# A change to a kernel

A Trainium2 kernel in Tile for eight cores. Each change is traced through the code before it is run; then its result is given, and at the end why.

## The inputs

From the reference program:

~~~python
kernel_name = 'mk_xattn_ffn_d1_seqx_r8_160c64'
~~~

The reference program's inputs, by name, type and shape, before any split over the cores:

~~~text
x: bfloat16 [4, 256, 256]
ctx_1024: bfloat16 [4, 256, 128]
L0_xattn_Wq: bfloat16 [128, 128]
L0_xattn_bq: bfloat16 [128]
L0_xattn_Wk: bfloat16 [128, 128]
L0_xattn_bk: bfloat16 [128]
L0_ffn_gate_w: bfloat16 [8, 256]
L0_ffn_w_gate: bfloat16 [8, 128, 256]
L0_ffn_w_up: bfloat16 [8, 128, 256]
L0_ffn_w_down: bfloat16 [8, 256, 128]
L0_ffn_sh_gate: bfloat16 [256, 256]
L0_ffn_sh_up: bfloat16 [256, 256]
L0_ffn_sh_down: bfloat16 [256, 256]
L0_ffn_se_gate_w: bfloat16 [1, 256]
~~~

## The kernel

This version passes the check below.

~~~python
import ml_dtypes
import numpy as np
import concourse.bass as bass
import concourse.tile as tile
from concourse import mybir
from concourse.libnrt import PhysicalAddress, get_dma_mask_from_physical, logical_to_physical_core_id
F32 = mybir.dt.float32
BF16 = mybir.dt.bfloat16
FP16 = mybir.dt.float16
ALU = mybir.AluOpType
ACTF = mybir.ActivationFunctionType
AX = mybir.AxisListType
ENG = mybir.EngineType
EPS = 1e-5
N_RANKS = 8
R8 = ("core_a", "core_b", "hbm")
def input_shard_spec():
    return {
        "x": (("core_a", "core_b"), "hbm", None),
        "ctx_1024": (("core_a", "core_b"), None, None),
        "L0_ffn_w_gate": (R8, None, None),
        "L0_ffn_w_up": (R8, None, None),
        "L0_ffn_w_down": (R8, None, None),
        "L0_ffn_sh_gate": (R8, None),
        "L0_ffn_sh_up": (R8, None),
        "L0_ffn_sh_down": (R8, None),
    }
def rank_phys(arm, r):
    return logical_to_physical_core_id(arm.logical - arm.logical % 8 + r)
def kernel(tc, ins, outs):
    nc = tc.nc
    with (
        tc.sbuf_pool(name="sb", bufs=1) as sb,
        tc.psum_pool(name="ps", bufs=1) as psp,
        tc.manual_schedule(),
    ):
        body(tc, nc, sb, psp, ins, outs[0])
def split_bf16(v):
    hi = float(np.float32(v).astype(ml_dtypes.bfloat16))
    lo = float(np.float32(v - hi).astype(ml_dtypes.bfloat16))
    return hi, lo
def body(tc, nc, sb, psp, ins, out):
    def sbt(name, shape, dt=BF16):
        return sb.tile(shape, dt, name=name, tag=name)
    def pst(bank, shape, dt=F32):
        return psp.tile(shape, dt, name=f"ps{bank}", tag=f"ps{bank}")
    PE, V, A, G, S = nc.tensor, nc.vector, nc.scalar, nc.gpsimd, nc.sync
    mm = PE.matmul
    wq_sb = sbt("wq_sb", [128, 128])
    wk_sb = sbt("wk_sb", [128, 128])
    ctx_sb = sbt("ctx_sb", [128, 2, 128])
    x_sb = sbt("x_sb", [128, 256])
    wg_sb = sbt("wg_sb", [128, 256])
    wu_sb = sbt("wu_sb", [128, 256])
    wd_sb = sbt("wd_sb", [128, 2, 128])
    ws_sb = sbt("ws_sb", [96, 256])
    bq_sb = sbt("bq_sb", [128, 1])
    gw_sb = sbt("gw_sb", [9, 256])
    S.dma_start(out=wq_sb[:], in_=ins["L0_xattn_Wq"][:])
    S.dma_start(out=wk_sb[:], in_=ins["L0_xattn_Wk"][:])
    S.dma_start(out=wg_sb[:], in_=ins["L0_ffn_w_gate"][:].rearrange("e h c -> (e h) c"))
    S.dma_start(out=x_sb[:], in_=ins["x"][:].rearrange("b l d -> (b l) d"))
    S.dma_start(out=wu_sb[:], in_=ins["L0_ffn_w_up"][:].rearrange("e h c -> (e h) c"))
    S.dma_start(out=gw_sb[0:8, :], in_=ins["L0_ffn_gate_w"][:])
    S.dma_start(out=wd_sb[:], in_=ins["L0_ffn_w_down"][:].rearrange("e (j p) h -> p (e j) h", p=128))
    A.preload_act_table(ACTF.Exp)
    ident = sbt("ident", [128, 128])
    junk = sbt("junk", [128, 128])
    jmat = sbt("jmat", [128, 2, 258])
    mhalf = sbt("mhalf", [128, 1], F32)
    mask = sbt("mask", [128, 9], F32)
    epsc = sbt("epsc", [128, 2])
    e_hi, e_lo = split_bf16((256 * EPS) ** 0.5)
    V.memset(junk[:], 0.0)
    V.memset(ident[:], 0.0)
    V.memset(jmat[:], -1.0 / 256)
    V.memset(jmat[:, :, 256:257], 1.0 / 256)
    V.memset(mhalf[:], -0.5)
    V.memset(mask[:, 8:9], 1.0)
    V.memset(epsc[:, 0:1], e_hi)
    V.memset(epsc[:, 1:2], e_lo)
    G.dma_start(out=ctx_sb[:], in_=ins["ctx_1024"][:].rearrange("b (p j) c -> p (b j) c", j=2))
    G.dma_start(out=bq_sb[:], in_=ins["L0_xattn_bq"][:].unsqueeze(1))
    G.affine_select(
        out=ident[:], in_=ident[:], compare_op=ALU.not_equal, fill=1.0, base=0,
        pattern=[[-1, 128]], channel_multiplier=1,
    )
    G.dma_start(out=ws_sb[0:32, :], in_=ins["L0_ffn_sh_gate"][:])
    G.dma_start(out=ws_sb[32:64, :], in_=ins["L0_ffn_sh_up"][:])
    G.dma_start(out=ws_sb[64:96, :], in_=ins["L0_ffn_sh_down"][:])
    G.dma_start(out=gw_sb[8:9, :], in_=ins["L0_ffn_se_gate_w"][:])
    for k in range(2):
        G.affine_select(
            out=jmat[:, k, 0:256], in_=jmat[:, k, 0:256], compare_op=ALU.not_equal,
            fill=1.0 - 1.0 / 256, base=k, pattern=[[-1, 256]], channel_multiplier=2,
        )
    mg = sbt("mg", [128, 2, 128])
    mu = sbt("mu", [128, 2, 128])
    ms = sbt("ms", [128, 2, 96])
    md = sbt("md", [128, 2, 128])
    wgT = sbt("wgT", [128, 8, 2, 128])
    wuT = sbt("wuT", [128, 8, 2, 128])
    wsT = sbt("wsT", [128, 8, 2, 96])
    wdT = sbt("wdT", [128, 8, 2, 128])
    every = sbt("every", [128, N_RANKS, 256])
    mine = sbt("mine", [128, 256])
    def flat(t):
        return t[:].rearrange("p r a b -> p r (a b)")
    def odd_even(t, k):
        return t[:].rearrange("p (c j) -> p j c", j=2)[:, k, :]
    with tc.collective(
        replica_groups=[list(range(N_RANKS))],
        shared_outs=[wgT[:], wuT[:], wsT[:], wdT[:], every[:]], sems=5,
    ) as cc:
        s_g, s_u, s_s, s_d, s_y = cc.sems
        def share(dst, src, sem):
            inc = cc.remote_dma_broadcast_einops(
                flat(dst), src[:].rearrange("p a b -> p (a b)"), remote_sem=sem, repeat="R p f -> S p R f")
            cc.wait_inc(sem, inc, acquire=[dst[:]])
        ps_j = pst(5, [128, 128])
        def warm(n):
            for _ in range(n):
                mm(ps_j[:], junk[:], junk[:], start=True, stop=True)
        warm(21)
        ps_a = pst(1, [128, 128])
        mm(ps_a[:], wq_sb[:], wk_sb[:], start=True, stop=True)
        a_hi = sbt("a_hi", [128, 128])
        a_lo = sbt("a_lo", [128, 128])
        A.copy(out=a_hi[:], in_=ps_a[:])
        ctxT = sbt("ctxT", [128, 256])
        ps_ct = [pst(0, [128, 128], BF16), pst(6, [128, 128], BF16)]
        for k in range(2):
            PE.transpose(ps_ct[k][:], ctx_sb[:, k, :], ident[:])
        for k in range(2):
            A.copy(out=ctxT[:, 128 * k:128 * k + 128], in_=ps_ct[k][:])
        V.tensor_tensor(out=a_lo[:], in0=ps_a[:], in1=a_hi[:], op=ALU.subtract)
        st1 = sbt("st1", [128, 6], F32)
        mv1 = sbt("mv1", [128, 2], F32)
        ve1 = sbt("ve1", [128, 1], F32)
        rstd1 = sbt("rstd1", [128, 1], F32)
        V.bn_stats(out=st1[:], in_=x_sb[:])
        V.bn_aggr(out=mv1[:], in_=st1[:])
        V.tensor_scalar(out=ve1[:], in0=mv1[:, 1:2], scalar1=EPS, scalar2=None, op0=ALU.add)
        u_hi = sbt("u_hi", [128, 2, 128])
        u_lo = sbt("u_lo", [128, 2, 128])
        ps_u = [pst(2, [128, 128]), pst(3, [128, 128])]
        ps_w = pst(4, [128, 2, 128], BF16)
        for c in range(2):
            PE.transpose(ps_w[:, c, :], wg_sb[:, c * 128:(c + 1) * 128], ident[:])
        for k in range(2):
            mm(ps_u[k][:], wk_sb[:], bq_sb[:].to_broadcast([128, 128]), start=True, stop=False)
        A.copy(out=mg[:], in_=ps_w[:])
        share(wgT, mg, s_g)
        for k in range(2):
            mm(ps_u[k][:], a_hi[:], ctxT[:, 128 * k:128 * k + 128], start=False, stop=False)
            mm(ps_u[k][:], a_lo[:], ctxT[:, 128 * k:128 * k + 128], start=False, stop=True)
        for k in range(2):
            A.copy(out=u_hi[:, k, :], in_=ps_u[k][:])
        for k in range(2):
            V.tensor_tensor(out=u_lo[:, k, :], in0=ps_u[k][:], in1=u_hi[:, k, :], op=ALU.subtract)
        G.tensor_tensor(out=rstd1[:], in0=ve1[:], in1=mhalf[:], op=ALU.pow)
        ps_x = pst(6, [128, 2, 128], BF16)
        for k in range(2):
            PE.transpose(ps_x[:, k, :], odd_even(x_sb, k), ident[:])
        xT = sbt("xT", [128, 2, 128])
        V.tensor_copy(out=xT[:], in_=ps_x[:])
        ps_e = [pst(0, [128, 256]), pst(1, [128, 256])]
        ps_wu = pst(5, [128, 2, 128], BF16)
        def turn_up(c):
            PE.transpose(ps_wu[:, c, :], wu_sb[:, c * 128:(c + 1) * 128], ident[:])
        mm(ps_e[0][:], u_hi[:, 0, :], ctxT[:], start=True, stop=False)
        turn_up(0)
        mm(ps_e[0][:], u_lo[:, 0, :], ctxT[:], start=False, stop=True)
        turn_up(1)
        mm(ps_e[1][:], u_hi[:, 1, :], ctxT[:], start=True, stop=False)
        mm(ps_e[1][:], u_lo[:, 1, :], ctxT[:], start=False, stop=True)
        A.copy(out=mu[:], in_=ps_wu[:])
        share(wuT, mu, s_u)
        ps_wd = pst(4, [128, 2, 224], BF16)
        for c in range(2):
            PE.transpose(ps_wd[:, c, 128:224], ws_sb[:, c * 128:(c + 1) * 128], ident[0:96, 0:96])
        for j in range(2):
            PE.transpose(ps_wd[:, j, 0:128], wd_sb[:, j, :], ident[:])
        ps_g = pst(7, [128, 2, 16], BF16)
        for k in range(2):
            PE.transpose(ps_g[:, k, 0:9], odd_even(gw_sb, k), ident[0:9, 0:9])
        pe = sbt("pe", [128, 2, 256], FP16)
        pb = sbt("pb", [128, 2, 256], FP16)
        nmax = sbt("nmax", [128, 2], F32)
        ssum = sbt("ssum", [128, 2], F32)
        rsum = sbt("rsum", [128, 2], F32)
        for k in range(2):
            V.tensor_reduce(out=nmax[:, k:k + 1], in_=ps_e[k][:], axis=AX.X, op=ALU.max, negate=True)
        for k in range(2):
            A.activation(pe[:, k, :], ps_e[k][:], ACTF.Exp, bias=nmax[:, k:k + 1], accum_out=ssum[:, k:k + 1])
        A.preload_act_table(ACTF.Silu)
        xh = sbt("xh", [128, 256])
        gwT = sbt("gwT", [128, 2, 9])
        V.tensor_copy(out=ms[:], in_=ps_wd[:, :, 128:224])
        share(wsT, ms, s_s)
        V.tensor_scalar(out=xh[:], in0=x_sb[:], scalar1=mv1[:, 0:1], scalar2=rstd1[:], op0=ALU.subtract, op1=ALU.mult)
        ps_y = pst(6, [128, 258])
        for k in range(2):
            mm(ps_y[:, 256:257], ident[:], epsc[:, k:k + 1], start=k == 0, stop=k == 1)
        for m in range(2):
            mm(ps_y[:, 0:256], xT[:, m, :], jmat[:, m, 0:256], start=m == 0, stop=False)
        ps_xh = pst(5, [128, 2, 128], BF16)
        for k in range(2):
            PE.transpose(ps_xh[:, k, :], odd_even(xh, k), ident[:])
        ps_gc = pst(7, [128, 2, 9])
        ps_xt = [pst(0, [128, 128]), pst(1, [128, 128])]
        gw_hi = sbt("gw_hi", [128, 2, 9])
        gw_lo = sbt("gw_lo", [128, 2, 9])
        xhT = sbt("xhT", [128, 2, 128])
        def inverse(k):
            V.reciprocal(out=rsum[:, k:k + 1], in_=ssum[:, k:k + 1])
        def normalise(k):
            V.tensor_scalar(out=pb[:, k, :], in0=pe[:, k, :], scalar1=rsum[:, k:k + 1], scalar2=None, op0=ALU.mult)
        inverse(0)
        V.tensor_scalar(out=gwT[:], in0=ps_g[:, :, 0:9], scalar1=0.5, scalar2=None, op0=ALU.mult)
        for k in range(2):
            for m in range(2):
                mm(ps_gc[:, k, :], jmat[:, m, 0:256].rearrange("p (c j) -> p j c", j=2)[:, k, :], gwT[:, m, :], start=m == 0, stop=m == 1)
        for m in range(2):
            s = slice(128 * m, 128 * m + 128)
            for k in range(2):
                mm(ps_xt[m][:], jmat[:, k, s], xT[:, k, :], start=k == 0, stop=False)
        normalise(0)
        inverse(1)
        normalise(1)
        V.tensor_copy(out=gw_hi[:], in_=ps_gc[:])
        rstd1x2 = sbt("rstd1x2", [128, 1], F32)
        V.tensor_scalar(out=rstd1x2[:], in0=rstd1[:], scalar1=2.0, scalar2=None, op0=ALU.mult)
        V.tensor_tensor(out=gw_lo[:], in0=ps_gc[:], in1=gw_hi[:], op=ALU.subtract)
        V.tensor_copy(out=xhT[:], in_=ps_xh[:])
        ptc = sbt("ptc", [128, 2, 258])
        ps_p = [pst(2, [128, 258]), pst(3, [128, 258])]
        for n in range(2):
            mm(ps_p[n][:, 0:257], pb[:, 0, n * 128:(n + 1) * 128], jmat[:, 0, 0:257], start=True, stop=False)
        for n in range(2):
            mm(ps_p[n][:, 0:257], pb[:, 1, n * 128:(n + 1) * 128], jmat[:, 1, 0:257], start=False, stop=True)
        ps_g2 = pst(7, [128, 2, 2, 9])
        for n in range(2):
            for m in range(2):
                mm(ps_g2[:, 0, n, :], pb[:, m, n * 128:(n + 1) * 128], gw_hi[:, m, :], start=m == 0, stop=False)
                mm(ps_g2[:, 0, n, :], pb[:, m, n * 128:(n + 1) * 128], gw_lo[:, m, :], start=False, stop=m == 1)
        i = 0
        for n in range(2):
            for g in (gw_hi, gw_lo):
                mm(ps_g2[:, 1, 0, :], xT[:, n, :], g[:, n, :], start=i == 0, stop=i == 3)
                i += 1
        V.tensor_copy(out=ptc[:, 0, 0:257], in_=ps_p[0][:, 0:257])
        A.copy(out=ptc[:, 1, 0:128], in_=ps_p[1][:, 0:128])
        A.copy(out=ptc[:, 1, 128:257], in_=ps_p[1][:, 128:257])
        A.copy(out=md[:], in_=ps_wd[:, :, 0:128])
        share(wdT, md, s_d)
        rt_hi = sbt("rt_hi", [128, 2, 9])
        rt_lo = sbt("rt_lo", [128, 2, 9])
        s0 = sbt("s0", [128, 9], F32)
        s0x2 = sbt("s0x2", [128, 8], F32)
        V.tensor_copy(out=rt_hi[:], in_=ps_g2[:, 0])
        V.tensor_copy(out=s0[:], in_=ps_g2[:, 1, 0, :])
        V.tensor_tensor(out=rt_lo[:], in0=ps_g2[:, 0], in1=rt_hi[:], op=ALU.subtract)
        V.tensor_scalar(out=s0x2[:], in0=s0[:, 0:8], scalar1=2.0, scalar2=None, op0=ALU.mult)
        x1T = sbt("x1T", [128, 2, 128])
        for m in range(2):
            s = slice(128 * m, 128 * m + 128)
            for n in range(2):
                mm(ps_xt[m][:], ptc[:, n, s], xhT[:, n, :], start=False, stop=n == 1)
            (A.copy if m == 0 else V.tensor_copy)(out=x1T[:, m, :], in_=ps_xt[m][:])
            if m == 0:
                for n in range(2):
                    mm(ps_y[:, 0:256], xhT[:, n, :], ptc[:, n, 0:256], start=False, stop=n == 1)
        sq = sbt("sq", [128, 258])
        ve2 = sbt("ve2", [128, 1], F32)
        rstd2 = sbt("rstd2", [128, 1], F32)
        y_sb = sbt("y_sb", [128, 256])
        A.activation(sq[:, 0:257], ps_y[:, 0:257], ACTF.Square, scale=1.0 / 16, accum_out=ve2[:])
        G.tensor_tensor(out=rstd2[:], in0=ve2[:], in1=mhalf[:], op=ALU.pow)
        ps_s = pst(7, [128, 2, 9])
        i = 0
        for g in (rt_hi, rt_lo):
            for n in range(2):
                mm(ps_s[:, 0, :], xT[:, n, :], g[:, n, :], start=i == 0, stop=i == 3)
                i += 1
        for n in range(2):
            mm(ps_s[:, 1, 0:1], xhT[:, n, :], ptc[:, n, 256:257], start=n == 0, stop=n == 1)
        ps_o = [pst(5, [128, 128]), pst(4, [128, 128])]
        def project(dst, w, lo, hi):
            for c in range(2):
                mm(dst, x1T[:, c, :], w[:, lo:hi, c, :], start=c == 0, stop=c == 1)
        def project_shared(dst, lo):
            for c in range(2):
                mm(dst, x1T[:, c, :], wsT[:, :, c, lo:lo + 32], start=c == 0, stop=c == 1)
        sgl = sbt("sgl", [128, 10, 128])
        act = sbt("act", [128, 10, 128])
        actT = sbt("actT", [128, 10, 128])
        diag = sbt("diag", [128, 9, 128])
        def silu(e, src):
            A.activation(sgl[:, e:e + 2, :], src, ACTF.Silu, scale=rstd2[:])
        def gate(e, src):
            V.tensor_tensor(out=act[:, e:e + 2, :], in0=src, in1=sgl[:, e:e + 2, :], op=ALU.mult)
        def diag_g(e, n):
            G.affine_select(
                out=diag[:, e:e + n, :], in_=cu[:, e:e + n].unsqueeze(2).to_broadcast([128, n, 128]),
                compare_op=ALU.is_equal, fill=0.0, base=0, pattern=[[0, n], [-1, 128]], channel_multiplier=1,
            )
        def turn(e, dst):
            mm(dst, act[:, e, :], diag[:, min(e, 8), :], start=True, stop=True)
        def down(e, last=False):
            for h in range(2):
                rhs = wdT[:, e, h, :] if e < 8 else wsT[:, 4 * h:4 * h + 4, e - 8, 64:96]
                mm(ps_o[h][:], actT[:, e, :], rhs, start=h == 0 and e == 0, stop=last)
        def pair(t):
            return t[:].rearrange("p (a b) c -> p a (b c)", a=2)
        def gu(e, bg, bu):
            g, u = pst(bg, [128, 2, 128]), pst(bu, [128, 2, 128])
            project(g[:], wgT, e, e + 2)
            project(u[:], wuT, e, e + 2)
            return g, u
        g0, u0, g2, u2 = (pst(b, [128, 2, 128]) for b in (2, 3, 0, 1))
        def half(dst, w, e, c):
            mm(dst[:], x1T[:, c, :], w[:, e:e + 2, c, :], start=c == 0, stop=c == 1)
        half(g0, wgT, 0, 0)
        half(g2, wgT, 2, 0)
        half(g0, wgT, 0, 1)
        half(g2, wgT, 2, 1)
        for c in range(2):
            half(u0, wuT, 0, c)
        for c in range(2):
            half(u2, wuT, 2, c)
        sc = sbt("sc", [128, 9], F32)
        top = sbt("top", [128, 8], F32)
        sc2 = sbt("sc2", [128, 8], F32)
        mu2 = sbt("mu2", [128, 1], F32)
        mhr = sbt("mhr", [128, 9], F32)
        th = sbt("th", [128, 9], F32)
        cu = sbt("cu", [128, 9], F32)
        V.scalar_tensor_tensor(out=sc[:], in0=ps_s[:, 0, :], scalar=rstd1[:], in1=s0[:], op0=ALU.mult, op1=ALU.add)
        V.scalar_tensor_tensor(out=sc2[:], in0=ps_s[:, 0, 0:8], scalar=rstd1x2[:], in1=s0x2[:], op0=ALU.mult, op1=ALU.add)
        V.max(out=top[:], in_=sc[:, 0:8])
        V.tensor_tensor(out=mu2[:], in0=ps_s[:, 1, 0:1], in1=mv1[:, 0:1], op=ALU.add)
        V.scalar_tensor_tensor(
            out=sc[:, 0:8], in0=sc2[:], scalar=top[:, 0:1], in1=top[:, 1:2].to_broadcast([128, 8]),
            op0=ALU.subtract, op1=ALU.subtract)
        V.tensor_scalar(out=mask[:, 0:8], in0=sc2[:], scalar1=0.5, scalar2=top[:, 1:2], op0=ALU.mult, op1=ALU.is_ge)
        G.tensor_scalar(out=mhr[:], in0=mask[:], scalar1=rstd2[:], scalar2=0.5, op0=ALU.mult, op1=ALU.mult)
        V.tensor_scalar(out=y_sb[:], in0=ps_y[:, 0:256], scalar1=mu2[:], scalar2=None, op0=ALU.add)
        A.activation(th[:], sc[:], ACTF.Tanh, scale=rstd2[:])
        silu(0, g0[:])
        V.scalar_tensor_tensor(out=cu[:], in0=th[:], scalar=1.0, in1=mhr[:], op0=ALU.add, op1=ALU.mult)
        V.tensor_scalar(out=diag[:, 8, :], in0=ident[:], scalar1=cu[:, 8:9], scalar2=None, op0=ALU.mult)
        gate(0, u0[:])
        diag_g(0, 2)
        diag_g(2, 3)
        diag_g(5, 3)
        g4, u4 = pst(5, [128, 2, 128]), pst(7, [128, 2, 128])
        project(g4[:], wgT, 4, 6)
        project(u4[:], wuT, 4, 6)
        silu(2, g2[:])
        gate(2, u2[:])
        silu(4, g4[:])
        gs, us = pst(6, [128, 8, 32]), pst(0, [128, 8, 32])
        g6, u6 = pst(2, [128, 2, 128]), pst(1, [128, 2, 128])
        project_shared(gs[:], 0)
        mm(ps_o[1][:], ident[:], y_sb[:, 128:256], start=True, stop=False)
        project(g6[:], wgT, 6, 8)
        silu(8, pair(gs))
        gate(4, u4[:])
        t0 = pst(3, [128, 2, 128])
        turn(0, t0[:, 0, :])
        turn(1, t0[:, 1, :])
        project_shared(us[:], 32)
        project(u6[:], wuT, 6, 8)
        A.copy(out=actT[:, 0:2, :], in_=t0[:])
        silu(6, g6[:])
        gate(8, pair(us))
        t2 = pst(6, [128, 2, 128])
        turn(2, t2[:, 0, :])
        turn(3, t2[:, 1, :])
        gate(6, u6[:])
        t4 = pst(7, [128, 2, 128])
        turn(4, t4[:, 0, :])
        turn(5, t4[:, 1, :])
        A.copy(out=actT[:, 2:4, :], in_=t2[:])
        A.copy(out=actT[:, 4:6, :], in_=t4[:])
        for e in range(2):
            down(e)
        t8 = pst(0, [128, 2, 128])
        turn(8, t8[:, 0, :])
        turn(9, t8[:, 1, :])
        V.tensor_copy(out=actT[:, 8:10, :], in_=t8[:])
        for e in range(2, 4):
            down(e)
        t6 = pst(2, [128, 128])
        t7 = pst(3, [128, 128])
        turn(6, t6[:])
        turn(7, t7[:])
        A.copy(out=actT[:, 6, :], in_=t6[:])
        V.tensor_copy(out=actT[:, 7, :], in_=t7[:])
        for e in (4, 5, 8, 9, 6, 7):
            down(e, e == 7)
        V.tensor_tensor(out=mine[:, 0:128], in0=ps_o[0][:], in1=y_sb[:, 0:128], op=ALU.add)
        A.copy(out=mine[:, 128:256], in_=ps_o[1][:])
        loaded = (wq_sb, wk_sb, ctx_sb, x_sb, wg_sb, wu_sb, wd_sb, ws_sb, bq_sb, gw_sb, wgT, wuT, wsT, wdT)
        S.keepalive_nop([S.lower_ap(t[:]) for t in loaded])
        S.clobber_nop([S.lower_ap(t[64:96]) for t in (mg, mu, ms, md)])
        for t in (mg, mu, ms, md):
            G.memset(t[0:1, 0, 0:1], 0.0)
        out_v = out[:].rearrange("b l d -> (b l) d").rearrange("(r p) d -> p r d", p=128)
        for arm in tc.SwitchCoreId([ENG.Pool, ENG.SP], n=128):
            r = arm.logical % 8
            me = arm.pa.phys
            root = rank_phys(arm, 0)
            root_pa = PhysicalAddress.from_phys(root)
            if r != 0:
                cc.remote_dma(
                    every[:, r, :], mine[:], remote_sem=s_y, pid=root_pa.pnc, routing_id=root_pa.rid,
                    dma_engine_mask=get_dma_mask_from_physical(me, root),
                )
            else:
                nc.sync.dma_start(out=out_v[:, 0, :], in_=mine[:])
                S.keepalive_nop([S.lower_ap(wq_sb[:])])
                senders = range(1, N_RANKS)
                total = sum(bin(get_dma_mask_from_physical(rank_phys(arm, k), root)).count("1") for k in senders)
                cc.wait_inc(s_y, total, acquire=[every[:]])
                nc.sync.dma_start(out=out_v[:, 1:N_RANKS, :], in_=every[:, 1:N_RANKS, :])
~~~

## The check

Each version is built for the chip and then run in the instruction-level simulator with its race detector on. The run must end, and the outputs must be finite and agree with the reference within bounds. A version can fail by a data race, a semaphore race, a deadlock, NaN or inf, wrong values, a read of memory that it has not written, or a refusal by the build. The simulator fills memory that was never written with NaN and refuses most reads of bytes that still belong to an earlier tile. Tile gives a tile its slot at its first write; tiles of one tag take their slots in the order in which the code first writes them, while other ready work may be reordered; a deadlock over slots is found when the kernel is built.

## Change 1, to the kernel above

~~~diff
--- before.py
+++ after.py
@@ -1,5 +1,3 @@
-import ml_dtypes
-import numpy as np
 import concourse.bass as bass
 import concourse.tile as tile
 from concourse import mybir
@@ -35,10 +33,6 @@
         tc.manual_schedule(),
     ):
         body(tc, nc, sb, psp, ins, outs[0])
-def split_bf16(v):
-    hi = float(np.float32(v).astype(ml_dtypes.bfloat16))
-    lo = float(np.float32(v - hi).astype(ml_dtypes.bfloat16))
-    return hi, lo
 def body(tc, nc, sb, psp, ins, out):
     def sbt(name, shape, dt=BF16):
         return sb.tile(shape, dt, name=name, tag=name)
@@ -69,16 +63,12 @@
     jmat = sbt("jmat", [128, 2, 258])
     mhalf = sbt("mhalf", [128, 1], F32)
     mask = sbt("mask", [128, 9], F32)
-    epsc = sbt("epsc", [128, 2])
-    e_hi, e_lo = split_bf16((256 * EPS) ** 0.5)
     V.memset(junk[:], 0.0)
     V.memset(ident[:], 0.0)
     V.memset(jmat[:], -1.0 / 256)
     V.memset(jmat[:, :, 256:257], 1.0 / 256)
     V.memset(mhalf[:], -0.5)
     V.memset(mask[:, 8:9], 1.0)
-    V.memset(epsc[:, 0:1], e_hi)
-    V.memset(epsc[:, 1:2], e_lo)
     G.dma_start(out=ctx_sb[:], in_=ins["ctx_1024"][:].rearrange("b (p j) c -> p (b j) c", j=2))
     G.dma_start(out=bq_sb[:], in_=ins["L0_xattn_bq"][:].unsqueeze(1))
     G.affine_select(
@@ -193,15 +183,12 @@
             V.tensor_reduce(out=nmax[:, k:k + 1], in_=ps_e[k][:], axis=AX.X, op=ALU.max, negate=True)
         for k in range(2):
             A.activation(pe[:, k, :], ps_e[k][:], ACTF.Exp, bias=nmax[:, k:k + 1], accum_out=ssum[:, k:k + 1])
-        A.preload_act_table(ACTF.Silu)
         xh = sbt("xh", [128, 256])
         gwT = sbt("gwT", [128, 2, 9])
-        V.tensor_copy(out=ms[:], in_=ps_wd[:, :, 128:224])
+        A.copy(out=ms[:], in_=ps_wd[:, :, 128:224])
         share(wsT, ms, s_s)
         V.tensor_scalar(out=xh[:], in0=x_sb[:], scalar1=mv1[:, 0:1], scalar2=rstd1[:], op0=ALU.subtract, op1=ALU.mult)
-        ps_y = pst(6, [128, 258])
-        for k in range(2):
-            mm(ps_y[:, 256:257], ident[:], epsc[:, k:k + 1], start=k == 0, stop=k == 1)
+        ps_y = pst(6, [128, 256])
         for m in range(2):
             mm(ps_y[:, 0:256], xT[:, m, :], jmat[:, m, 0:256], start=m == 0, stop=False)
         ps_xh = pst(5, [128, 2, 128], BF16)
@@ -216,6 +203,7 @@
             V.reciprocal(out=rsum[:, k:k + 1], in_=ssum[:, k:k + 1])
         def normalise(k):
             V.tensor_scalar(out=pb[:, k, :], in0=pe[:, k, :], scalar1=rsum[:, k:k + 1], scalar2=None, op0=ALU.mult)
+        rstd1x2 = sbt("rstd1x2", [128, 1], F32)
         inverse(0)
         V.tensor_scalar(out=gwT[:], in0=ps_g[:, :, 0:9], scalar1=0.5, scalar2=None, op0=ALU.mult)
         for k in range(2):
@@ -227,12 +215,13 @@
                 mm(ps_xt[m][:], jmat[:, k, s], xT[:, k, :], start=k == 0, stop=False)
         normalise(0)
         inverse(1)
+        V.tensor_scalar(out=rstd1x2[:], in0=rstd1[:], scalar1=2.0, scalar2=None, op0=ALU.mult)
         normalise(1)
         V.tensor_copy(out=gw_hi[:], in_=ps_gc[:])
-        rstd1x2 = sbt("rstd1x2", [128, 1], F32)
-        V.tensor_scalar(out=rstd1x2[:], in0=rstd1[:], scalar1=2.0, scalar2=None, op0=ALU.mult)
         V.tensor_tensor(out=gw_lo[:], in0=ps_gc[:], in1=gw_hi[:], op=ALU.subtract)
-        V.tensor_copy(out=xhT[:], in_=ps_xh[:])
+        A.copy(out=xhT[:], in_=ps_xh[:])
+        A.copy(out=md[:], in_=ps_wd[:, :, 0:128])
+        share(wdT, md, s_d)
         ptc = sbt("ptc", [128, 2, 258])
         ps_p = [pst(2, [128, 258]), pst(3, [128, 258])]
         for n in range(2):
@@ -249,11 +238,10 @@
             for g in (gw_hi, gw_lo):
                 mm(ps_g2[:, 1, 0, :], xT[:, n, :], g[:, n, :], start=i == 0, stop=i == 3)
                 i += 1
-        V.tensor_copy(out=ptc[:, 0, 0:257], in_=ps_p[0][:, 0:257])
-        A.copy(out=ptc[:, 1, 0:128], in_=ps_p[1][:, 0:128])
-        A.copy(out=ptc[:, 1, 128:257], in_=ps_p[1][:, 128:257])
-        A.copy(out=md[:], in_=ps_wd[:, :, 0:128])
-        share(wdT, md, s_d)
+        for lo, hi in ((0, 128), (128, 257)):
+            A.copy(out=ptc[:, 0, lo:hi], in_=ps_p[0][:, lo:hi])
+            V.tensor_copy(out=ptc[:, 1, lo:hi], in_=ps_p[1][:, lo:hi])
+        A.preload_act_table(ACTF.Silu)
         rt_hi = sbt("rt_hi", [128, 2, 9])
         rt_lo = sbt("rt_lo", [128, 2, 9])
         s0 = sbt("s0", [128, 9], F32)
@@ -263,28 +251,22 @@
         V.tensor_tensor(out=rt_lo[:], in0=ps_g2[:, 0], in1=rt_hi[:], op=ALU.subtract)
         V.tensor_scalar(out=s0x2[:], in0=s0[:, 0:8], scalar1=2.0, scalar2=None, op0=ALU.mult)
         x1T = sbt("x1T", [128, 2, 128])
-        for m in range(2):
-            s = slice(128 * m, 128 * m + 128)
-            for n in range(2):
-                mm(ps_xt[m][:], ptc[:, n, s], xhT[:, n, :], start=False, stop=n == 1)
-            (A.copy if m == 0 else V.tensor_copy)(out=x1T[:, m, :], in_=ps_xt[m][:])
-            if m == 0:
-                for n in range(2):
-                    mm(ps_y[:, 0:256], xhT[:, n, :], ptc[:, n, 0:256], start=False, stop=n == 1)
-        sq = sbt("sq", [128, 258])
-        ve2 = sbt("ve2", [128, 1], F32)
+        st2 = sbt("st2", [128, 6], F32)
+        mv2 = sbt("mv2", [128, 2], F32)
         rstd2 = sbt("rstd2", [128, 1], F32)
         y_sb = sbt("y_sb", [128, 256])
-        A.activation(sq[:, 0:257], ps_y[:, 0:257], ACTF.Square, scale=1.0 / 16, accum_out=ve2[:])
-        G.tensor_tensor(out=rstd2[:], in0=ve2[:], in1=mhalf[:], op=ALU.pow)
-        ps_s = pst(7, [128, 2, 9])
-        i = 0
-        for g in (rt_hi, rt_lo):
+        def attend_t(m):
             for n in range(2):
-                mm(ps_s[:, 0, :], xT[:, n, :], g[:, n, :], start=i == 0, stop=i == 3)
-                i += 1
-        for n in range(2):
-            mm(ps_s[:, 1, 0:1], xhT[:, n, :], ptc[:, n, 256:257], start=n == 0, stop=n == 1)
+                mm(ps_xt[m][:], ptc[:, n, 128 * m:128 * m + 128], xhT[:, n, :], start=False, stop=n == 1)
+        attend_t(0)
+        V.tensor_copy(out=x1T[:, 0, :], in_=ps_xt[0][:])
+        for n in range(2):
+            mm(ps_y[:], xhT[:, n, :], ptc[:, n, 0:256], start=False, stop=n == 1)
+        V.bn_stats(out=st2[:], in_=ps_y[:])
+        V.bn_aggr(out=mv2[:], in_=st2[:])
+        attend_t(1)
+        V.tensor_copy(out=x1T[:, 1, :], in_=ps_xt[1][:])
+        G.tensor_scalar(out=rstd2[:], in0=mv2[:, 1:2], scalar1=EPS, scalar2=-0.5, op0=ALU.add, op1=ALU.pow)
         ps_o = [pst(5, [128, 128]), pst(4, [128, 128])]
         def project(dst, w, lo, hi):
             for c in range(2):
@@ -323,6 +305,14 @@
             mm(dst[:], x1T[:, c, :], w[:, e:e + 2, c, :], start=c == 0, stop=c == 1)
         half(g0, wgT, 0, 0)
         half(g2, wgT, 2, 0)
+        ps_s = pst(7, [128, 2, 9])
+        i = 0
+        for g in (rt_hi, rt_lo):
+            for n in range(2):
+                mm(ps_s[:, 0, :], xT[:, n, :], g[:, n, :], start=i == 0, stop=i == 3)
+                i += 1
+        for n in range(2):
+            mm(ps_s[:, 1, 0:1], xhT[:, n, :], ptc[:, n, 256:257], start=n == 0, stop=n == 1)
         half(g0, wgT, 0, 1)
         half(g2, wgT, 2, 1)
         for c in range(2):
~~~

### Trace

1. Hunks, in order:
   - The numpy and ml_dtypes imports, `split_bf16`, `epsc` and its two memsets go.
   - The Silu preload moves from after the Exp activations to after the `ptc` copies.
   - The `ms` copy (bank 4 to SBUF) moves from V to A.
   - `ps_y` (bank 6) shrinks from 258 to 256 columns and loses the `epsc` matmuls.
   - `rstd1x2` is written earlier on V.
   - The `xhT` copy (bank 5) moves to A, and the `md` copy (bank 4) with `share(wdT, md, s_d)` moves ahead of the `ps_p` matmuls.
   - The `ptc` copies are split as row 0 on A (bank 2) and row 1 on V (bank 3), each in columns 0:128 and 128:257.
   - `sq`, `ve2` and the Square activation are replaced by `st2`, `mv2`, `bn_stats`, `bn_aggr` and a Pool `tensor_scalar` with add and pow. `attend_t` replaces the loop over m, and both x1T copies are on V.
   - The `ps_s` matmuls (bank 7) move between the first and second halves of g0 and g2.

2. Does a removed name still have a reader? `np` and `ml_dtypes` were used only in `split_bf16`, and `e_hi`, `e_lo` only in the `epsc` memsets. `epsc` was read only by the removed matmuls. `sq` and `ve2` have no printed reader left. `EPS` stays and `mhalf` stays for rstd1. The slice `s` remains defined in the jmat loop, and `attend_t` writes its slice out. No dangling name.

3. `ms` on A. `A.copy(out=ms[:], in_=ps_wd[:, :, 128:224])` gives shapes [128,2,96] on both sides. The source is bf16 in PSUM, and the Trainium skill's PSUM page allows ScalarE to read any dtype at element alignment; column 128 starts at byte 256. The transposes that write it come before the gate transposes on PE. A has just issued two Exps that need `nmax` from V, and V needs nothing from `ms`. No loop of waits forms.

4. `ps_y` accumulation. Trip m=0 uses `start=True` on columns 0:256 of bank 6, m=1 adds, then after `attend_t(0)` the n=0 and n=1 matmuls use `start=False` and the last one stops. Does anything else start a group in bank 6 between? `ps_xh` is bank 5, `ps_gc` and `ps_g2` bank 7, `ps_xt` banks 0 and 1, `ps_p` banks 2 and 3. Bank 6 is left alone until `gs`, first written after `y_sb` has read `ps_y`. The bits set by m=0 survive, so the sum is complete over all 256 columns, and no read of column 256 remains: `bn_stats` takes 256 columns and `y_sb` takes 0:256.

5. `xhT` and `md` on A. The A queue runs Exp 0, Exp 1, ms, xhT, md, ptc row 0 twice, x1T none, then Silu work. xhT needs `ps_xh`, whose transposes need `xh` on V, which needs `rstd1` from Pool; none of these needs a later A instruction. PE between `ps_xh` and `ps_p` runs `ps_gc` and `ps_xt`. `ps_gc` needs `gwT` on V, and `ps_xt` needs bank 0 and 1 freed by the Exps, which are earlier on A. `pb` is V work from `pe`, `ssum`. The queue drains.

6. Does the early `md` share upset the collective? Order of shares stays g, u, s, d, with the same `s_d` and the same increment. `md` rests on `ps_wd[:, :, 0:128]` from `wd_sb`, both complete well before. If its wait sits on the Pool queue, rstd1 precedes it and rstd2 follows it, exactly the relative order of the earlier text. The data of every rank's `md` send comes only from local work placed ahead of it, and no cross-rank cycle shows in the printed lines. The body of the share helper's library call is not shown.

7. `ptc` coverage: trip one writes columns 0:128 of both rows and trip two 128:257. `attend_t(0)` reads 0:128, `attend_t(1)` 128:256, `ps_y` 0:256, `ps_s` reads 256:257. All are written, and column 256 comes from `jmat[:, k, 256:257]`. A reads only bank 2 and V only bank 3, so the two engines do not meet in a bank. Tile orders g0's first write to bank 2 behind A's last read, and u0's to bank 3 behind V's.

8. `rstd1x2` reads `rstd1` on V after `xh`, which already read the same tile. The write precedes `sc2`, its only reader. Closed by the dependency on `rstd1`.

9. Statistics. `bn_stats` takes [128,256] fp32 from bank 6, a single PSUM input, within the one-input limit. `st2` is [128,6] and `mv2` [128,2], fp32, the shapes already used for x. Is `mv2[:, 1:2]` the same quantity as before? The old value was the sum of (y/16)² plus (sqrt(256·EPS)/16)², that is mean(y²)+EPS. `ps_y` is centred, because `xT` meets jmat = I − 1/256 and `ptc` columns hold P^T·jmat; so mean(y) is about 0 up to bf16 rounding. Variance plus EPS then matches, and variance removes any residual mean as the layer norm wants.

10. `G.tensor_scalar(out=rstd2[:], in0=mv2[:, 1:2], scalar1=EPS, scalar2=-0.5, op0=ALU.add, op1=ALU.pow)`. Operands are SBUF, so Pool's ban on PSUM does not apply; `mv2` is the SBUF result of `bn_aggr`. Pool already runs `tensor_scalar` for `mhr` and pow in `tensor_tensor` for rstd1. The combination of pow with an immediate is new, and the Trainium skill does not say whether it is accepted. No printed line contradicts it. The result is (var+EPS)^-0.5, the intended value.

11. Queue order after the edit. PE: attend_t(0), ps_y, attend_t(1), half(g0,·,0), half(g2,·,0), ps_s, second halves. V: ptc row 1, rt_hi, s0, rt_lo, s0x2, x1T row 0, bn_stats, bn_aggr, x1T row 1. V's bn_stats waits for ps_y, which PE runs before anything that needs V's x1T. half(g2) writes bank 0, which waits for the x1T row 0 copy; that copy waits only for attend_t(0). half(g0,·,1) needs x1T row 1, which waits for attend_t(1). u2 in bank 1 also follows that copy. No cycle.

12. `ps_s` inside open groups. g0 (bank 2) and g2 (bank 0) are open while `ps_s` starts groups in bank 7. The PSUM page limits a start's clearing to its own bank, so g0 and g2 keep their bits. `ps_s[:, 0, :]` finishes its four matmuls before `ps_s[:, 1, 0:1]` starts, and data survives a clear of bits. Bank 7's earlier tile `ps_g2` is last read by rt_lo on V, ahead of x1T. u4 takes bank 7 after sc, sc2 and mu2 have read `ps_s`. The order in tag ps7 is unchanged.

13. Activation tables. A runs Copy between Exp and the Silu preload; no Square remains. Tanh and Silu follow the preload as they did. Nothing in the move changes which function is active.

14. Weighing. No fault was found on any schedule. The riskiest new item is Pool's add-then-pow with immediates; the riskiest new access is V's `bn_stats` on bank 6, closed by the `stop=n == 1` matmul it depends on and by `ps_y` being written over its whole [128,256]. The forecast is that the version should pass, with a small allowance for a builder refusal of that Pool instruction.

Verdict before the run: it passes the check (chance of passing: 88 in 100).

### Result

The version was refused by the build.

~~~text
AssertionError: tensor_scalar on nc.gpsimd: op0=add and op1=pow must each be one of bypass, add, subtract, mult, max, min, is_equal, is_gt, is_ge, is_le, is_lt, the Pool engine's TENSOR_SCALAR op set (neuron-cc: NCC_IXCG966 "Instruction engine check failed (Pool)"; a bit-vector op pair is a Vector-engine-only form there, NCC_IBIR766). not_equal and the bit-vector ops run on nc.vector.tensor_scalar; divide, pow, mod and abs_max on neither engine's tensor_scalar
~~~

## Trying a fix

The message refuses a `tensor_scalar` on `nc.gpsimd` with op0=add and op1=pow: its list for that engine has add but not pow, and it says that pow runs on neither engine's `tensor_scalar`. The only such line is `G.tensor_scalar(out=rstd2[:], in0=mv2[:, 1:2], scalar1=EPS, scalar2=-0.5, ...)`, which the change brought in. Step 10 called the pair new but accepted it. Moving the line to V would not help. The other Pool `tensor_scalar`, for `mhr`, uses mult twice and is allowed. A repair has to give (variance + EPS)^-0.5 without that form. The first norm shows it: V adds EPS into `ve1`, then Pool's `tensor_tensor` raises it to `mhalf`. A [128, 1] fp32 `ve2` takes the sum here, and `mhalf`, which the change kept, holds -0.5.

~~~diff
--- before.py
+++ after.py
@@ -254,4 +254,5 @@
         st2 = sbt("st2", [128, 6], F32)
         mv2 = sbt("mv2", [128, 2], F32)
+        ve2 = sbt("ve2", [128, 1], F32)
         rstd2 = sbt("rstd2", [128, 1], F32)
         y_sb = sbt("y_sb", [128, 256])
@@ -265,7 +266,8 @@
         V.bn_stats(out=st2[:], in_=ps_y[:])
         V.bn_aggr(out=mv2[:], in_=st2[:])
+        V.tensor_scalar(out=ve2[:], in0=mv2[:, 1:2], scalar1=EPS, scalar2=None, op0=ALU.add)
         attend_t(1)
         V.tensor_copy(out=x1T[:, 1, :], in_=ps_xt[1][:])
-        G.tensor_scalar(out=rstd2[:], in0=mv2[:, 1:2], scalar1=EPS, scalar2=-0.5, op0=ALU.add, op1=ALU.pow)
+        G.tensor_tensor(out=rstd2[:], in0=ve2[:], in1=mhalf[:], op=ALU.pow)
         ps_o = [pst(5, [128, 128]), pst(4, [128, 128])]
         def project(dst, w, lo, hi):
~~~

Both instructions copy forms that the passing kernel uses for `ve1` and `rstd1`, so the build should accept them. `ve2` is one fp32 column, less than the removed `sq`. The added V instruction waits only for `bn_aggr`, and Pool waits only for `ve2`, so no loop of waits arises. The refusal came before the rest of the change was checked, so a fault in the moved `ps_s` matmuls or in the values could still show; the trace found none there. Chance of passing: 90 in 100.

The patched version passed the check.

The run confirms that the build accepts the V add and the Pool `tensor_tensor` pow, and that the rest of the change passes with them in the simulator; the patched version was not run on a chip. The patch cures the fault for the check. It gives up the single Pool instruction for (variance + EPS)^-0.5: V now runs one more instruction, ahead of its second `x1T` copy. The moved hunks were tested only together.

## Why change 1 failed

The deciding rule comes from the message: both ops of a `tensor_scalar` on `nc.gpsimd` must come from that instruction's own list, so the opcode decides, not a shape or a buffer. Before the change, EPS reached the second norm through the `epsc` matmuls and the Square sum, and Pool's only power instructions were `tensor_tensor` with `mhalf`, a form the build accepts.

On a chip. The build refuses this version, so no program exists and nothing reaches a chip.

The trace in hindsight. Step 10 went wrong. It quoted the exact instruction and called pow with an immediate new, then let it pass with "No printed line contradicts it." Its support was that Pool already ran `tensor_scalar` for `mhr` and pow in `tensor_tensor` for `rstd1`. Those are two different instructions with separate op sets, and `mhr` uses only `mult`, so neither shows that `tensor_scalar` accepts `pow`.

The printed kernel held a hint: `rstd1` is formed by a V `tensor_scalar` add into `ve1`, then a Pool `tensor_tensor` pow against the memset tile `mhalf`. That is a long way round if one fused `tensor_scalar` were allowed. It is a hint, not proof; the op list appears only in the message. The patched version takes the same way for `rstd2`.

Step 6 hedged on a wait on the Pool queue. `cc.wait_inc` as called here only declares the coming count and holds no engine, so that condition was moot. Step 14 did allow for a refusal of that instruction by the builder, and the run that passed showed no second fault.

To carry over. When a change brings in a `tensor_scalar` or gives one another op, check both op0 and op1 against that instruction's own op set on that engine. Seeing `pow` pass in `tensor_tensor`, or `tensor_scalar` pass with `mult`, does not cover the combination.
